# A change to a kernel

A Trainium2 kernel in Tile. Each change is traced through the code before it is run; then its result is given, and at the end why.

## The inputs

From the reference program:

~~~python
kernel_name = 'mk_gnn_ffn_d1_gnn_r16_0bcf02'
def setup_inputs(seed: int=0):
    np.random.seed(seed)
    _w = jnp.asarray
    def _rec_inputs():
        import jax
        import jax.numpy as jnp
        _gk = jax.random.key(seed)
        x = -0.0002117 + 1 * jax.random.normal(jax.random.fold_in(_gk, 1), (6250, 256), jnp.float32)
        _s = jax.random.randint(jax.random.fold_in(_gk, 2), (50000,), 0, 6250, jnp.int32)
        _d = jax.random.randint(jax.random.fold_in(_gk, 3), (50000,), 0, 6250, jnp.int32)
        _loop = jnp.arange(6250, dtype=jnp.int32)
        src = jnp.concatenate([_s, _d, _loop])
        dst = jnp.concatenate([_d, _s, _loop])
        _o = jnp.argsort(dst, stable=True)
        src = src[_o]
        dst = dst[_o]
        return (x, src, dst)
    x, src, dst = _rec_inputs()
    def _L0_gnn_setup():
        import jax, jax.numpy as jnp
        import numpy as np
        N_NODES = 6250
        N_EDGES = 100000
        IN_FEATS = 256
        OUT_FEATS = 256
        key = jax.random.key(seed)
        k1, k2, k3, k4, k5, k6 = jax.random.split(key, 6)
        h = jax.random.normal(k1, (N_NODES, IN_FEATS), dtype=jnp.float32)
        norm = jax.random.uniform(k2, (N_NODES, 1), dtype=jnp.float32)
        W = jax.random.normal(k3, (OUT_FEATS, IN_FEATS), dtype=jnp.float32) * (1.0 / np.sqrt(IN_FEATS))
        b = jax.random.normal(k4, (OUT_FEATS,), dtype=jnp.float32) * 0.01
        src = jax.random.randint(k5, (N_EDGES,), 0, N_NODES, dtype=jnp.int32)
        dst = jax.random.randint(k6, (N_EDGES,), 0, N_NODES, dtype=jnp.int32)
        return {'h': h, 'norm': norm, 'W': W, 'b': b, 'src': src, 'dst': dst}
    _L0_gnn_all = _L0_gnn_setup()
    _L0_gnn_in = {k: v for k, v in _L0_gnn_all.items() if k in ('W', 'b')}
    del _L0_gnn_all
    def _L0_ffn_setup():
        import jax, jax.numpy as jnp
        import numpy as np
        B, S, D, H, E, K = (8, 512, 256, 1024, 8, 2)
        key = jax.random.key(seed)
        ks = jax.random.split(key, 7)
        s_in = 1.0 / np.sqrt(D)
        s_hid = 1.0 / np.sqrt(H)
        return {'x': jax.random.normal(ks[0], (B, S, D), dtype=jnp.float32), 'Wg': jax.random.uniform(ks[1], (E, D), jnp.float32, -s_in, s_in), 'bg': jax.random.uniform(ks[2], (E,), jnp.float32, -s_in, s_in), 'W1': jax.random.uniform(ks[3], (E, H, D), jnp.float32, -s_in, s_in), 'b1': jax.random.uniform(ks[4], (E, H), jnp.float32, -s_in, s_in), 'W2': jax.random.uniform(ks[5], (E, D, H), jnp.float32, -s_hid, s_hid), 'b2': jax.random.uniform(ks[6], (E, D), jnp.float32, -s_hid, s_hid)}
    _L0_ffn_all = _L0_ffn_setup()
    _L0_ffn_in = {k: v for k, v in _L0_ffn_all.items() if k in ('Wg', 'bg', 'W1', 'b1', 'W2', 'b2')}
    del _L0_ffn_all
    return {'x': x, 'src': src, 'dst': dst, 'L0_gnn_W': _L0_gnn_in['W'], 'L0_gnn_b': _L0_gnn_in['b'], 'L0_ffn_Wg': _L0_ffn_in['Wg'], 'L0_ffn_bg': _L0_ffn_in['bg'], 'L0_ffn_W1': _L0_ffn_in['W1'], 'L0_ffn_b1': _L0_ffn_in['b1'], 'L0_ffn_W2': _L0_ffn_in['W2'], 'L0_ffn_b2': _L0_ffn_in['b2']}
~~~

## The kernel

This version passes the check below. Parts that the changes do not touch are left out, as marked.

~~~python
from contextlib import ExitStack
import concourse.bass as bass
import concourse.tile as tile
from concourse import mybir
from concourse._compat import with_exitstack
F32 = mybir.dt.float32
BF16 = mybir.dt.bfloat16
F16 = mybir.dt.float16
I32 = mybir.dt.int32
U32 = mybir.dt.uint32
SP = mybir.EngineType.SP
ACT = mybir.EngineType.Activation
AF = mybir.ActivationFunctionType
OP = mybir.AluOpType
PSUM = bass.MemoryType.PSUM
DRAM = bass.MemoryType.DRAM
P = 128
N = 6250
NT = 49
NP = NT * P
LAST = N - (NT - 1) * P
D = 256
E = 106250
NC = 831
PADS = NC * P - E
NE = 8
H = 1024
HB = H // P
EPS = 1e-5
FT = 256
CAP = 27 * FT
# ... lines 32 to 57 stand in the diff
ANY_HC = 16
ANY_LAG = 8
ANY_STEPS = (2 * N + NE * (FT - 1)) // FT
def ranges():
    found = []
    for c in range(NC):
# ... lines 64 to 66 left out
        lo = next(n for n in range(N) if 17 * (n + 1) + off(n + 1) > c * P)
        hi = max(n for n in range(lo, min(N, lo + 400)) if 17 * n - off(n) <= c * P + P - 1)
        found.append((lo, hi))
    return found
def windows():
    found = []
    for c, (lo, hi) in enumerate(ranges()):
        if not found or hi >= found[-1][0] + P:
            found.append((min(lo // Q * Q, NP - P), []))
        assert found[-1][0] <= lo and hi < found[-1][0] + P
        found[-1][1].append(c)
    assert all(a[0] < b[0] for a, b in zip(found, found[1:])) and found[-1][0] % P == 0
    return found
WINDOWS = windows()
# ... lines 81 to 87 stand in the diff
        t, p = divmod(n0, P)
        n = min({0: 128, 64: 64}.get(p, 32), n1 - n0)
        parts.append((t, p, p + n))
        n0 += n
    return parts
class Shared:
    pass
def root(nc, pool, y, v, shape):
    r = pool.tile(shape, F32, name="rs")
    nc.scalar.activation(r, v, AF.Sqrt)
    nc.vector.reciprocal(y, r)
    s = pool.tile(shape, F32, name="rs2")
    nc.vector.tensor_mul(s, y, y)
    nc.vector.tensor_mul(s, s, v)
    nc.vector.tensor_scalar(s, s, -0.5, 1.5, op0=OP.mult, op1=OP.add)
    nc.vector.tensor_mul(y, y, s)
@with_exitstack
def in_order(ctx: ExitStack, tc: tile.TileContext, g: Shared, srcT, dstT, low):
    nc = tc.nc
    dram = ctx.enter_context(tc.tile_pool(name="fdram", bufs=1, space=DRAM))
    table = dram.tile([NP, 2 * D], F16, name="ftable")
    hq = dram.tile([NE * P, CAP, 2], F32, name="fhq")
    yq = dram.tile([P + USUAL * FT, D], F32, name="fyq")
    keep = ctx.enter_context(tc.tile_pool(name="fkeep", bufs=1))
# ... lines 112 to 115 left out
    below = keep.tile([P, P], BF16, name="below")
    every = keep.tile([P, P], BF16, name="every")
# ... lines 118 to 120 left out
    at = keep.tile([P, NT, 2], F32, name="at")
    bounds = keep.tile([P, NT, 2], F32, name="bounds")
# ... lines 123 to 125 left out
    filled = keep.tile([P, NE], F32, name="filled")
# ... lines 127 to 129 left out
    ordered = keep.tile([P, 2 * P + SLOTS, 2], F32, name="ordered")
    most = keep.tile([P, NE], F32, name="most")
# ... lines 132 to 134 left out
    with (tc.manual_schedule(), tc.tile_pool(name="fdeg", bufs=2) as deg,
          tc.tile_pool(name="fdegp", bufs=1, space=PSUM) as degp):
        dst = deg.tile([P, NC], I32, name="dst", bufs=1)
        nc.sync.dma_start(dst, dstT)
        base = deg.tile([P, NC], I32, name="base", bufs=1)
        nc.scalar.dma_start(base, low)
        for t in range(0, NT, GROUP):
            full = min(GROUP, NT - 1 - t)
# ... lines 143 to 148 left out
        nc.sync.dma_start(gbs, g.gb.to_broadcast([P, D]))
        nc.scalar.dma_start(wg, g.Wg.rearrange("(k p) e -> p k e", p=P))
        nc.scalar.dma_start(bgs, g.bg.to_broadcast([P, NE]))
        nc.gpsimd.iota(g.col_i, pattern=[[1, 2 * P]], base=0, channel_multiplier=0)
        nc.gpsimd.iota(g.jp, pattern=[[1, P]], base=0, channel_multiplier=-1)
        nc.gpsimd.iota(g.pid_i, pattern=[[0, 1]], base=0, channel_multiplier=1)
        nc.vector.memset(g.blank, 0.0)
# ... lines 156 to 162 stand in the diff
        rel = deg.tile([P, NC], I32, name="rel", bufs=1)
        nc.vector.tensor_sub(rel, dst, base)
        part2 = deg.tile([P, NC], I32, name="part2", bufs=1)
        nc.vector.tensor_scalar(part2, rel, 15, None, op0=OP.bitwise_and)
        lo = deg.tile([P, NC], BF16, name="lo", bufs=1)
        nc.scalar.activation(lo, part2, AF.Copy)
        part = deg.tile([P, NC], I32, name="part", bufs=1)
        nc.vector.tensor_scalar(part, rel, 4, None, op0=OP.arith_shift_right)
        hi = deg.tile([P, NC], BF16, name="hi", bufs=1)
        nc.scalar.activation(hi, part, AF.Copy)
        nc.scalar.activation(g.rel, rel, AF.Copy)
# ... lines 174 to 181 stand in the diff
        t0 = 0
        for step, t1 in DONE:
            nc.gpsimd.memset(bounds[:, t0:t1, :], float(P + (step + 1) * FT))
            t0 = t1
        nc.gpsimd.memset(every, 1.0)
        nc.gpsimd.memset(ordered, 0.0)
        nc.gpsimd.memset(most, 0.0)
        for key, held in keeps.items():
# ... lines 190 to 196 stand in the diff
        c16 = deg.tile([16, 2, NT, 8], F16, name="c16", bufs=1)
        cut = deg.tile([P, 2, NT], F32, name="cut", bufs=1)
        def look(n):
            nonlocal seen
# ... lines 201 to 225 stand in the diff
            count = counts.pop(k).rearrange("l (t h) -> l t h", h=8)
            nc.vector.tensor_copy(c16[:, 0, t0:t1, :], count)
            nc.vector.tensor_sub(c16[:, 1, t0:t1, :], count, c16[:, 0, t0:t1, :])
        pds, cols = {}, {}
        def degrees(k0, k1):
            t0, t1 = k0 * GROUP, k1 * GROUP
            pds[k0] = degp.tile([P, t1 - t0], F32, name="pd")
            for h in range(8):
                for i in range(2):
                    nc.tensor.matmul(pds[k0], fold[:, h, :], c16[:, i, t0:t1, h],
                                     start=(h + i == 0), stop=(h + i == 8))
        def moments(k0, k1):
            t0, t1 = k0 * GROUP, k1 * GROUP
            n = t1 - t0
            v = deg.tile([P, 2, n], F32, name="v")
            nc.vector.tensor_scalar(v[:, 1], pds.pop(k0), 1.0, None, op0=OP.max)
            twice = deg.tile([P, n], F32, name="twice")
            nc.vector.tensor_add(twice, st[:, t0:t1, 1], st[:, t0:t1, 4])
            apart = deg.tile([P, n], F32, name="apart")
            nc.vector.tensor_sub(apart, st[:, t0:t1, 1], st[:, t0:t1, 4])
            nc.vector.scalar_tensor_tensor(apart, apart, 0.25, apart, op0=OP.mult, op1=OP.mult)
            nc.vector.tensor_add(v[:, 0], st[:, t0:t1, 2], st[:, t0:t1, 5])
            nc.vector.scalar_tensor_tensor(v[:, 0], v[:, 0], 1.0 / D, apart, op0=OP.mult, op1=OP.add)
            nc.vector.tensor_scalar(v[:, 0], v[:, 0], EPS, None, op0=OP.add)
            r = deg.tile([P, 2, n], F32, name="rs")
            nc.scalar.activation(r, v, AF.Sqrt)
            cols[k0] = twice, v, r
        def columns(k0, k1):
            t0, t1 = k0 * GROUP, k1 * GROUP
            twice, v, r = cols.pop(k0)
            rt = deg.tile([P, 2, t1 - t0], F32, name="rt")
            nc.vector.reciprocal(rt, r)
            nc.vector.scalar_tensor_tensor(r, rt, -0.5, rt, op0=OP.mult, op1=OP.mult)
            nc.vector.tensor_mul(r, r, v)
            nc.vector.scalar_tensor_tensor(rt, r, 1.5, rt, op0=OP.add, op1=OP.mult)
            times, plus = cut[:, 0, t0:t1], cut[:, 1, t0:t1]
            nc.vector.scalar_tensor_tensor(times, rt[:, 0], UP, rt[:, 1], op0=OP.mult, op1=OP.mult)
            nc.vector.scalar_tensor_tensor(twice, twice, 0.5, times, op0=OP.mult, op1=OP.mult)
            nc.vector.scalar_tensor_tensor(plus, rt[:, 1], UP * SHIFT, twice, op0=OP.mult, op1=OP.subtract)
            nc.vector.tensor_scalar(g.norm[:, t0:t1], rt[:, 1], 1.0 / UP, None, op0=OP.mult)
        hf, tab = {}, {}
        def scaled(k):
            hf[k] = deg.tile([P, GROUP, D], F32, name="hf", bufs=3)
            for i in range(GROUP):
                t = k * GROUP + i
                if k >= SHARED and i >= 4:
                    nc.vector.tensor_scalar(hf[k][:, i, :], g.xr[:, t, :], cut[:, 0, t:t + 1], cut[:, 1, t:t + 1],
                                            op0=OP.mult, op1=OP.add)
                else:
                    nc.scalar.activation(hf[k][:, i, :], g.xr[:, t, :], AF.Identity, bias=cut[:, 1, t:t + 1],
                                         scale=cut[:, 0, t:t + 1])
# ... lines 277 to 327 stand in the diff
        nc.vector.tensor_scalar(below, g.jp, 0.0, None, op0=OP.is_gt)
        nc.vector.tensor_scalar(head, g.col_f[:, :NE], float(CAP), None, op0=OP.mult)
        nc.vector.tensor_copy(filled, head)
        nc.vector.tensor_copy(taken, head)
        nc.vector.tensor_scalar(valid, g.pid, float(LAST), None, op0=OP.is_lt)
        nc.vector.tensor_scalar(dump, valid, -float(2 * QR), float(2 * QR), op0=OP.mult, op1=OP.add)
    wts = ctx.enter_context(tc.tile_pool(name="fwts", bufs=3))
    work = ctx.enter_context(tc.tile_pool(name="fwork", bufs=2))
    psp = ctx.enter_context(tc.tile_pool(name="fpsp", bufs=2, space=PSUM))
    rowp = tc.tile_pool(name="frow", bufs=ROWS)
    rows, masks, sums = {}, {}, {}
    h2s, slots, columns_of = {}, {}, {}
# ... lines 340 to 343 left out
    def gather(c):
        rows[c] = rowpool.tile([P, 2 * D], F16, name="rows")
        nc.gpsimd.indirect_dma_start(
            out=rows[c], out_offset=None, in_=table[:, :],
            in_offset=bass.IndirectOffsetOnAxis(ap=g.src[:, c:c + 1], axis=0))
    def mask(c):
        masks[c] = work.tile([P, P], F16, name="mask", bufs=MASKS + 3)
        r = (P - BASE[c] % P) % P
        nc.vector.tensor_scalar(masks[c], g.col_b[:, r:r + P], g.rel[:, c:c + 1], None, op0=OP.is_equal)
    def add_up(c):
        w = WINDOW[c]
        chunks = WINDOWS[w][1]
        if c == chunks[0]:
            sums[w] = psp.tile([P, 2 * D], F32, name="ps")
        nc.tensor.matmul(sums[w], masks.pop(c), rows.pop(c), start=(c == chunks[0]), stop=(c == chunks[-1]))
    def centre():
        part = keep.tile([P, P], F32, name="part")
        nc.vector.memset(part, 1.0 / D)
        pm = psp.tile([P, D], F32, name="pt", bufs=1)
        for k in range(2):
            nc.tensor.matmul(pm, part, gw[:, k, :D], start=(k == 0), stop=(k == 1))
# ... lines 365 to 405 left out
        for step in range(USUAL - SHORT, USUAL):
# ... lines 407 to 427 left out
    def turn_sum(t):
        pt = psp.tile([P, 2, P], F32, name="pt", bufs=1)
# ... lines 430 to 437 left out
        pl = psp.tile([P, D + NE], F32, name="pt", bufs=1)
# ... lines 439 to 441 left out
    def route(t):
# ... lines 443 to 445 left out
        nc.vector.scalar_tensor_tensor(xt, pl[:, :D], g.norm[:, t:t + 1], xt, op0=OP.mult, op1=OP.add)
        score = work.tile([P, NE], F32, name="score")
        nc.vector.scalar_tensor_tensor(score, pl[:, D:], g.norm[:, t:t + 1], xg[:, t, :], op0=OP.mult, op1=OP.add)
        yield
# ... lines 450 to 454 left out
        nc.vector.tensor_scalar(v, mv[:, 1:2], EPS, None, op0=OP.add)
        yield
# ... lines 457 to 459 left out
        nc.vector.tensor_scalar(guess, half, -1.0, float(0x5f3759df), op0=OP.mult, op1=OP.add)
# ... lines 461 to 464 left out
        for i in range(3):
            if i == 1:
                yield
            nc.vector.tensor_scalar(r, rstd, rstd, vh, op0=OP.mult, op1=OP.mult)
            nc.vector.tensor_scalar(rstd, r, 1.5, rstd, op0=OP.add, op1=OP.mult)
        yield
        nc.vector.scalar_tensor_tensor(score, minus, mv[:, 0:1], score, op0=OP.mult, op1=OP.add)
        sc = work.tile([P, NE], F32, name="sc")
        nc.vector.scalar_tensor_tensor(sc, score, rstd, bgs, op0=OP.mult, op1=OP.add)
# ... lines 474 to 476 left out
        nc.vector.max_index(ix, mx, sc)
        ixf = work.tile([P, 2], F32, name="ixf")
        nc.vector.tensor_copy(ixf, ix[:, 0:2])
        yield
        sel = work.tile([P, 2, NE], F32, name="sel")
        for j in range(2):
# ... lines 483 to 491 stand in the diff
            nc.vector.tensor_scalar(front, front, valid, None, op0=OP.mult)
        ex = work.tile([P, 1], F32, name="ex")
        nc.vector.tensor_sub(ex, mx[:, 1:2], mx[:, 0:1])
        nc.scalar.activation(ex, ex, AF.Exp)
        yield
        for _ in range(LATE[t]):
# ... lines 498 to 509 stand in the diff
        nc.vector.reciprocal(pr[:, 0:1], pr[:, 1:2])
        nc.vector.tensor_mul(pr[:, 1:2], ex, pr[:, 0:1])
        col = work.tile([1, 2, NE], I32, name="col")
        nc.vector.tensor_sub(col[:, 0], filled[0:1, :], head[0:1, :])
        columns_of[t] = col
# ... lines 515 to 529 stand in the diff
        slots[t] = work.tile([P, 2 * P], F32, name="slots", bufs=1)
        nc.vector.tensor_scalar(slots[t], g.places, slotf[:, 0:1], None, op0=OP.is_equal)
        nc.vector.scalar_tensor_tensor(slots[t], g.places, slotf[:, 1:2], slots[t], op0=OP.is_equal, op1=OP.add)
        yield
        sort(t)
        yield
        posf = pos[:, t, :]
        for j in range(2):
            nc.vector.scalar_tensor_tensor(scr, sel[:, j], 1.0, place, op0=OP.mult, op1=OP.mult,
                                           accum_out=posf[:, j:j + 1])
        if t == NT - 1:
            nc.vector.tensor_scalar(posf, posf, dump, None, op0=OP.add)
        nc.vector.tensor_scalar(at[:, t, :], posf, float(LATER), None, op0=OP.add)
        if t == NT - 1:
            nc.vector.tensor_scalar(at[:, t, :], at[:, t, :], valid, None, op0=OP.mult)
# ... lines 545 to 547 left out
    def sort(t):
        px = psp.tile([P, 2, 2 * P], F32, name="px", bufs=1)
# ... lines 550 to 552 left out
    def send(t):
        col = columns_of.pop(t)
        why = "a queue never holds more than all nodes, nor a tile more than two rows for each"
        to = nc.values_load_multi_w_load_instructions(
            col[:, 0], engines=(SP,), min_val=0, max_val=CAP - SLOTS, skip_runtime_bounds_check_because=why)[1]
        of = nc.values_load_multi_w_load_instructions(
            col[:, 1], engines=(SP,), min_val=0, max_val=2 * P, skip_runtime_bounds_check_because=why)[1]
        for e in range(NE):
            nc.sync.dma_start(hq[e * P:(e + 1) * P, bass.ds(to[e], SLOTS), :], ordered[:, bass.ds(of[e], SLOTS), :])
# ... lines 562 to 568 stand in the diff
        nc.vector.tensor_sub(left, filled, taken)
        lm = work.tile([P, NE], F32, name="lm")
        nc.vector.max(lm, left)
        li = work.tile([P, NE], U32, name="li")
        nc.vector.max_index(li, lm, left)
        lf = work.tile([P, 1], F32, name="lf")
        nc.vector.tensor_copy(lf, li[:, 0:1])
        yield
        which = work.tile([P, NE], F32, name="which")
        nc.vector.tensor_scalar(which, g.col_f[:, :NE], lf, None, op0=OP.is_equal)
        upto = work.tile([P, NE], F32, name="upto")
        nc.vector.scalar_tensor_tensor(upto, taken, float(n), filled, op0=OP.add, op1=OP.min)
        assert seen == placed
        first = work.tile([P, NE], F32, name="first")
        nc.vector.scalar_tensor_tensor(first, upto, -float(n), head, op0=OP.add, op1=OP.max)
        yield
        of = work.tile([P, 3], F32, name="of")
        scr = work.tile([P, NE], F32, name="scr")
        for i, v in enumerate((first, taken, upto)):
            nc.vector.scalar_tensor_tensor(scr, which, 1.0, v, op0=OP.mult, op1=OP.mult, accum_out=of[:, i:i + 1])
        go = work.tile([P, 2], I32, name="go", bufs=5)
        nc.vector.tensor_scalar(go[:, 0:1], lf, float(P), None, op0=OP.mult)
        nc.vector.scalar_tensor_tensor(go[:, 1:2], lf, -float(CAP), of[:, 0:1], op0=OP.mult, op1=OP.add)
        steps[step] = dict(go=go, known=seen)
        yield
        more = work.tile([P, NE], F32, name="more")
        nc.vector.tensor_sub(more, upto, taken)
        nc.vector.tensor_mul(more, more, which)
        nc.vector.tensor_add(taken, taken, more)
        assert known >= seen
        to = work.tile([P, 1], F32, name="to")
        nc.vector.tensor_scalar(to, of[:, 0:1], -1.0, float(P + step * FT - LATER), op0=OP.mult, op1=OP.add)
        mine = work.tile([P, NT, 2], F32, name="mine")
# ... lines 602 to 607 stand in the diff
        f["w1"] = wts.tile([P, W1C], F32, name="w1")
        nc.sync.dma_start(f["w1"], g.W1[bass.ds(f["we"], P), :])
    def load_rows(step):
        f = steps[step]
        assert sent >= f["known"]
        col = nc.values_load(f["go"][0:1, 1:2], engines=(SP,), min_val=0, max_val=CAP - FT)
        f["xT"] = work.tile([P, FT, 2], F32, name="xT", bufs=4)
        n = rows_of(step)
        nc.sync.dma_start(f["xT"][:, :n, :], hq[bass.ds(f["we"], P), bass.ds(col, n), :])
# ... lines 617 to 620 left out
    def fetch(step):
        for _ in choose(step):
            yield
            if step in steps and "w1" not in steps[step]:
                load_first(step)
        while sent < steps[step]["known"]:
            yield
        load_rows(step)
        load_second(step)
    def up(step, b):
# ... lines 631 to 633 left out
        if b == 0:
            f["hid"] = work.tile([P, HB, FT], F32, name="hid")
        if b % 2 == 0:
            f["ph"] = psp.tile([P, 2, FT], F32, name="ph")
# ... lines 638 to 649 left out
            f["py"] = psp.tile([P, D], F32, name="py")
        for b in (2 * (i % 4), 2 * (i % 4) + 1):
            nc.tensor.matmul(f["py"], f["hid"][:, b, a * P:(a + 1) * P], f["w2"][:, b * D:(b + 1) * D],
                             start=(b == 0), stop=(b == HB - 1))
        if i % 4 == 3:
            y = work.tile([P, D], F32, name="y", bufs=4)
            nc.vector.tensor_add(y, f["py"], f["w2"][:, HB * D:])
# ... lines 657 to 663 left out
    def plan_at(s, fn, *args):
        tasks.setdefault(s, []).append((fn, args))
    def run(parts):
        for _ in parts:
            pass
    def in_parts(s, fn, *args):
        def part(s):
            if next(parts, True) is None:
                tasks.setdefault(s + 1, []).insert(0, (part, (s + 1,)))
        parts = fn(*args)
        plan_at(s, part, s)
    earliest = {}
    for t in range(NT):
        s = FINAL[t] + 1
        plan_at(s + 4, turn_sum, t)
        plan_at(s + 7, linear, t)
        in_parts(s + 8, route, t)
        s += LATE[t]
        for i, step in enumerate(k for k, tile in enumerate(FOLLOWS) if tile == t):
            in_parts(s + 17 + 4 * i, fetch, step)
# ... lines 684 to 691 left out
    plan_at(30, clear_results)
    chosen = loaded1 = loaded2 = len(FOLLOWS)
    all_sent = FINAL[NT - 1] + 1 + 22
    cur = 0
    done = 0
    def results(t0, t1, bound):
# ... lines 698 to 704 stand in the diff
        free_order(r, [w for step, w in writes if step > upto], "rows of later steps aren't read")
        reads.append(r)
        return t, j, yb
    def add_in(t, j, yb):
        nc.vector.scalar_tensor_tensor(g.xr[:, t, :], yb, prob[:, t, j:j + 1], g.xr[:, t, :],
                                       op0=OP.mult, op1=OP.add)
    def store(t0, t1, engine=None):
        engine = engine or nc.scalar
        full = min(t1, NT - 1)
        if full > t0:
            engine.dma_start(g.out[t0 * P:full * P, :].rearrange("(t p) d -> p t d", p=P), g.xr[:, t0:full, :])
        if t1 == NT:
            engine.dma_start(g.out[(NT - 1) * P:N, :], g.xr[:LAST, NT - 1, :])
    def next_piece(s):
        nonlocal cur, done
        step = done
        if step >= USUAL or "xT" not in steps.get(step, {}) or s < earliest.get(step, 0):
# ... lines 722 to 727 left out
        if cur == HB + 4 * rows_of(step) // P:
            done += 1
            cur = 0
    with tc.manual_schedule():
        with rowp as rowpool:
# ... lines 733 to 736 left out
            for s in range(NC):
                if s + AHEAD < NC:
                    gather(s + AHEAD)
                if s + MASKS < NC:
                    mask(s + MASKS)
                add_up(s)
                for fn, args in tasks.pop(s, []):
                    fn(*args)
                next_piece(s)
                if s % 4 == 0 and earliest.get(done + 1, NC) <= s:
                    next_piece(s)
        with tc.tile_pool(name="ftail", bufs=2) as pool:
# ... lines 749 to 754 stand in the diff
            def take():
                nonlocal got, stored
                t, j, yb = pend.pop(0)[1]
                add_in(t, j, yb)
                got += 1
# ... lines 760 to 765 stand in the diff
                if s > all_sent:
# ... lines 767 to 772 stand in the diff
                    if loaded1 < min(chosen, done + (cur >= HB) + 3):
                        load_first(loaded1)
                        load_rows(loaded1)
                        loaded1 += 1
                was = done
# ... lines 778 to 809 stand in the diff
            for t, j, yb in last:
                add_in(t, j, yb)
                if j:
                    store(t, t + 1, nc.sync if t % 2 else nc.scalar)
@with_exitstack
def any_order(ctx: ExitStack, tc: tile.TileContext, g: Shared, dstT):
    nc = tc.nc
    consts = ctx.enter_context(tc.tile_pool(name="aconsts", bufs=1))
    src, xr, norm = g.src, g.xr, g.norm
    gW, gb, Wg, bg, W1, W2, out = g.gW, g.gb, g.Wg, g.bg, g.W1, g.W2, g.out
    dram = ctx.enter_context(tc.tile_pool(name="adram", bufs=1, space=DRAM))
    table = dram.tile([NP, D], F32, name="table")
    hq = dram.tile([QR + P, D], F32, name="hq")
    yq = dram.tile([ANY_STEPS * FT, D], F32, name="yq")
    sums = [dram.tile([NP + P, D], F32, name=f"sums{k}") for k in range(COPIES)]
    dst = consts.tile([P, NC], I32, name="dst")
    nc.sync.dma_start(dst, dstT)
    for t in range(0, NT, GROUP):
        full = min(GROUP, NT - 1 - t)
# ... lines 829 to 831 left out
    jp = consts.tile([P, P], I32, name="jp")
    nc.gpsimd.iota(jp, pattern=[[1, P]], base=0, channel_multiplier=-1)
    col_i = consts.tile([P, P], I32, name="col_i")
    nc.gpsimd.iota(col_i, pattern=[[1, P]], base=0, channel_multiplier=0)
    spare_i = consts.tile([P, 1], I32, name="spare_i")
    nc.gpsimd.iota(spare_i, pattern=[[0, 1]], base=NP, channel_multiplier=1)
    ident = consts.tile([P, P], F32, name="ident")
    nc.vector.tensor_scalar(ident, jp, 0.0, None, op0=OP.is_equal)
    before = consts.tile([P, P], F32, name="before")
    nc.vector.tensor_scalar(before, jp, 0.0, None, op0=OP.is_lt)
    col_f = consts.tile([P, P], F32, name="col_f")
    nc.vector.tensor_copy(col_f, col_i)
    col_b = consts.tile([P, P], BF16, name="col_b")
    nc.vector.tensor_copy(col_b, col_i)
    spare = consts.tile([P, 1], F32, name="spare")
    nc.vector.tensor_copy(spare, spare_i)
    below = consts.tile([P, P], BF16, name="below")
    nc.vector.tensor_scalar(below, jp, 0.0, None, op0=OP.is_gt)
    every = consts.tile([P, P], BF16, name="every")
    nc.vector.memset(every, 1.0)
    ones = consts.tile([1, P], F32, name="ones")
# ... lines 853 to 879 left out
    with (tc.tile_pool(name="adeg", bufs=2) as deg, tc.tile_pool(name="alin", bufs=2) as lin,
          tc.tile_pool(name="adegp", bufs=1, space=PSUM) as degp,
          tc.tile_pool(name="alinp", bufs=2, space=PSUM) as linp):
        zero = deg.tile([P, 10, D], F32, name="zero", bufs=1)
# ... lines 884 to 887 left out
        part = deg.tile([P, NC], I32, name="part", bufs=1)
        hi = deg.tile([P, NC], BF16, name="hi", bufs=1)
        nc.vector.tensor_scalar(part, dst, 7, None, op0=OP.arith_shift_right)
        nc.vector.tensor_copy(hi, part)
        part2 = deg.tile([P, NC], I32, name="part2", bufs=1)
        lo = deg.tile([P, NC], BF16, name="lo", bufs=1)
        nc.vector.tensor_scalar(part2, dst, P - 1, None, op0=OP.bitwise_and)
        nc.vector.tensor_copy(lo, part2)
        count = degp.tile([P, NT], F32, name="count")
        for c0 in range(0, NC, ANY_HC):
            n = min(ANY_HC, NC - c0)
            ol = deg.tile([P, ANY_HC, P], BF16, name="ol")
            nc.vector.tensor_tensor(ol[:, :n, :], col_b[:, None, :].to_broadcast([P, n, P]),
                                    lo[:, c0:c0 + n].unsqueeze(2).to_broadcast([P, n, P]), op=OP.is_equal)
            oh = deg.tile([P, ANY_HC, NT], BF16, name="oh")
# ... lines 903 to 907 left out
        nc.vector.tensor_scalar(degs, count, 1.0, None, op0=OP.max)
        rsqrt(deg, norm, degs, [P, NT])
        for t0 in range(0, NT, 7):
            mv, rstd = layernorm_stats(lin, range(t0, t0 + 7), 7)
            y = lin.tile([P, 7, D], F32, name="y")
            for i in range(7):
                h = normalise(lin, t0 + i, i, mv, rstd)
                pt = linp.tile([P, 2, P], F32, name="pt")
# ... lines 916 to 919 left out
                py = linp.tile([P, D], F32, name="py")
# ... lines 921 to 925 left out
    with (tc.tile_pool(name="aedge", bufs=4) as edge,
          tc.tile_pool(name="aedgep", bufs=3, space=PSUM) as edgep):
        dstf = edge.tile([P, NC], F32, name="dstf", bufs=1)
        nc.vector.tensor_copy(dstf, dst)
        rows, same, index = {}, {}, {}
# ... lines 931 to 935 left out
        def compare(c0, n):
# ... lines 937 to 941 left out
            scr = edge.tile([P, P], F32, name="scr")
# ... lines 943 to 947 left out
            first = edge.tile([P, 4], F32, name="first")
# ... lines 949 to 976 left out
    keep = ctx.enter_context(tc.tile_pool(name="akeep", bufs=1))
    work = ctx.enter_context(tc.tile_pool(name="awork", bufs=2))
    ffnp = ctx.enter_context(tc.tile_pool(name="affnp", bufs=2, space=PSUM))
# ... lines 980 to 987 left out
    filled = keep.tile([P, NE], F32, name="filled")
# ... lines 989 to 998 left out
    blank = keep.tile([P, 2 * FT // P, D], F32, name="blank")
# ... lines 1000 to 1006 left out
    def mix(tiles):
# ... lines 1008 to 1023 left out
        for i, t in enumerate(tiles):
            nc.vector.tensor_scalar(h2[:, i, :], xr[:, t, :], mv[:, i, 0:1], rstd[:, i:i + 1],
                                    op0=OP.subtract, op1=OP.mult)
            pt = ffnp.tile([P, 2, P], F32, name="pt")
# ... lines 1028 to 1031 left out
            pg = ffnp.tile([P, NE], F32, name="pt")
# ... lines 1033 to 1049 left out
        sel = work.tile([P, 2, n, NE], F32, name="sel")
# ... lines 1051 to 1055 left out
        both = work.tile([P, n, NE], BF16, name="both")
        nc.vector.tensor_add(both, sel[:, 0], sel[:, 1])
        pp = ffnp.tile([P, 2, n, NE], F32, name="pt")
        nc.tensor.matmul(pp[:, 0], below, both, start=True, stop=True)
        nc.tensor.matmul(pp[:, 1], every, both, start=True, stop=True)
        place = work.tile([P, n, NE], F32, name="place")
# ... lines 1062 to 1065 left out
        scr = work.tile([P, NE], F32, name="scr")
# ... lines 1067 to 1074 left out
        part = work.tile([P, n, 2], I32, name="part")
# ... lines 1076 to 1087 left out
    def choose(step):
# ... lines 1089 to 1099 left out
        scr = work.tile([P, NE], F32, name="scr")
        nc.vector.scalar_tensor_tensor(scr, which, 1.0, taken, op0=OP.mult, op1=OP.mult, accum_out=rowf)
        nc.vector.scalar_tensor_tensor(taken, which, float(FT), taken, op0=OP.mult, op1=OP.add)
# ... lines 1103 to 1141 left out
            py = ffnp.tile([P, D], F32, name="py")
# ... lines 1143 to 1150 left out
    done = started = 0
    def advance(upto):
        nonlocal pending, done, started
        while done < upto:
            while started < min(upto, done + 2):
                fetched.append(fetch(started))
                started += 1
            f = fetched.pop(0)
            hid = up(*f)
            if pending is not None:
                down(*pending)
            pending = (*f, hid)
            done += 1
    for k, tiles in enumerate(groups):
# ... lines 1165 to 1167 left out
        advance(min(ANY_STEPS, max(0, tiles[-1] + 1 - ANY_LAG)) if k + 1 < len(groups) else ANY_STEPS)
    down(*pending)
    nc.vector.tensor_add(within, within, start)
    for k, tiles in enumerate(groups):
        for t in tiles:
            for j in range(2):
                yb = work.tile([P, D], F32, name="yb", bufs=6)
                ixs = work.tile([P, 1], I32, name="ixs", bufs=4)
                nc.vector.tensor_copy(ixs, within[:, t, j:j + 1])
                nc.gpsimd.indirect_dma_start(
                    out=yb, out_offset=None, in_=yq[:, :],
                    in_offset=bass.IndirectOffsetOnAxis(ap=ixs, axis=0))
                nc.vector.scalar_tensor_tensor(xr[:, t, :], yb, prob[:, t, j:j + 1], xr[:, t, :],
                                               op0=OP.mult, op1=OP.add)
        t0, t1 = tiles[0], tiles[-1] + 1
        full = min(t1, NT - 1)
        if full > t0:
            nc.sync.dma_start(out[t0 * P:full * P, :].rearrange("(t p) d -> p t d", p=P), xr[:, t0:full, :])
        if t1 == NT:
            nc.sync.dma_start(out[(NT - 1) * P:N, :], xr[:LAST, NT - 1, :])
@with_exitstack
def gnn_ffn(ctx: ExitStack, tc: tile.TileContext, x, srcT, dstT, low, gW, gb, Wg, bg, W1, W2, out):
# ... lines 1190 to 1192 left out
    consts = ctx.enter_context(tc.tile_pool(name="consts", bufs=1))
    g.rel = consts.tile([P, NC], F32, name="rel")
    g.src = consts.tile([P, NC], I32, name="src")
    g.jp = consts.tile([P, P], I32, name="jp")
    g.col_i = consts.tile([P, 2 * P], I32, name="col_i")
    g.pid_i = consts.tile([P, 1], I32, name="pid_i")
    g.ident = consts.tile([P, P], F32, name="ident")
    g.col_b = consts.tile([P, 2 * P], BF16, name="col_b")
    g.col_f = consts.tile([P, NT], F32, name="col_f")
# ... lines 1202 to 1208 stand in the diff
    g.outside = consts.tile([P, 1], F32, name="outside")
    g.bad = consts.tile([1, 1], I32, name="bad")
    in_order(tc, g, srcT, dstT, low)
    with tc.If(nc.values_load(g.bad[0:1, 0:1], min_val=0, max_val=1) == 1):
        any_order(tc, g, dstT)
def kernel(x, src, dst, L0_gnn_W, L0_gnn_b, L0_ffn_Wg, L0_ffn_bg, L0_ffn_W1, L0_ffn_b1, L0_ffn_W2, L0_ffn_b2):
# ... lines 1215 to 1217 left out
    def edges(v, pad):
        return np.ascontiguousarray(np.concatenate([np.asarray(v), pad]).reshape(NC, P).T)
    pad_src = np.zeros(PADS, np.int32)
    pad_dst = np.arange(NP + P - PADS, NP + P, dtype=np.int32)
    arrays = {
# ... lines 1223 to 1225 left out
        "low": np.ascontiguousarray(np.tile(np.asarray(BASE, np.int32)[None, :], (P, 1))),
# ... lines 1227 to 1230 left out
        "W1": np.ascontiguousarray(np.concatenate([
            np.asarray(L0_ffn_W1).transpose(0, 2, 1).reshape(NE, 2, P, H).transpose(0, 2, 1, 3).reshape(NE * P, 2 * H),
            np.asarray(L0_ffn_b1).reshape(NE, HB, P).transpose(0, 2, 1).reshape(NE * P, HB)], axis=1)),
        "W2": np.ascontiguousarray(np.concatenate([
            np.asarray(L0_ffn_W2).transpose(0, 2, 1).reshape(NE, HB, P, D).transpose(0, 2, 1, 3).reshape(NE * P, HB * D),
            np.repeat(np.asarray(L0_ffn_b2), P, axis=0)], axis=1)),
    }
    nc = bacc.Bacc("TRN2", target_bir_lowering=False, num_devices=1)
    args = [nc.dram_tensor(f"in_{n}", a.shape, mybir.dt.from_np(a.dtype), kind="ExternalInput").ap()
            for n, a in arrays.items()]
    args.append(nc.dram_tensor("out", (N, D), F32, kind="ExternalOutput").ap())
# ... lines 1242 to 1245 left out
~~~

## The check

Each version is built for the chip and then run in the instruction-level simulator with its race detector on. The run must end, and the outputs must be finite and agree with the reference within bounds. A version can fail by a data race, a semaphore race, a deadlock, NaN or inf, wrong values, a read of memory that it has not written, or a refusal by the build. The simulator fills memory that was never written with NaN and refuses most reads of bytes that still belong to an earlier tile. Tile gives a tile its slot at its first write; tiles of one tag take their slots in the order in which the code first writes them, while other ready work may be reordered; a deadlock over slots is found when the kernel is built. The race detector takes semaphore waits and drains, with what follows from them, as order. Queue order serves between TensorE's matmuls and transposes, except in the row-tile case below; on another engine it does not order a compute instruction's write after an earlier compute instruction's read, whatever the distance. It also counts as data races, when nothing orders them, two engines on one PSUM bank and 32-partition quadrant, reads included; two matmuls from different row tiles of one tiling mode into one bank and quadrant; and two Pool instructions in which different Q7 cores both read or both write the same 16 partitions, the cores being counted from each operand's start partition. A wait on an engine's compute instruction covers its earlier compute instructions. Most reads of SBUF or PSUM bytes last written under another tensor's name are refused, padding included.

## Change 1, to the kernel above

~~~diff
--- before.py
+++ after.py
@@ -32,26 +32,24 @@
 QR = NE * CAP
 SLOTS = 64
 FIRST_STEP = 3
-EXTRA = (42, 44, 46)
+EXTRA = (19,)
 FOLLOWS = [t for t in range(FIRST_STEP, NT) for _ in range(1 + (t in EXTRA))]
-USUAL = len(FOLLOWS) + 7
-SHORT = 4
+USUAL = len(FOLLOWS) + 9
+SHORT = 5
 W1C = 2 * H + HB
 W2C = HB * D + D
 Q = 32
 SPREAD = 4.0
 AHEAD = 6
 UP = 2.0 ** 11
+WAITING = 20
 MASKS = 6
 ROWS = 24
-HC = 64
 GROUP = 7
-SETS = ((0, 1), (1, 3), (3, 5), (5, 7))
 SHARED = 3
-APART = 5
 SHIFT = 1.0 / 16
-DONE = ((40, 29), (42, 33), (43, 34), (44, 35), (45, 36), (46, 38), (47, 39), (48, 40), (49, 41), (50, 42),
-        (51, 44), (52, 45), (53, 46), (54, 47), (USUAL - 1, NT))
+DONE = ((40, 31), (42, 33), (44, 34), (45, 35), (46, 37), (47, 38), (48, 39), (49, 40), (50, 42), (51, 43),
+        (52, 44), (53, 45), (54, 46), (USUAL - 1, NT))
 LATER = 1 << 17
 COPIES = 3
 ANY_AHEAD = 12
@@ -81,7 +79,8 @@
 WINDOW = [w for w, (n0, chunks) in enumerate(WINDOWS) for c in chunks]
 BASE = [WINDOWS[w][0] for w in WINDOW]
 FINAL = [max(chunks[-1] for n0, chunks in WINDOWS if n0 < (t + 1) * P) for t in range(NT)]
-LATE = [(3 if FINAL[t + 1] - FINAL[t] == 9 else 2) if t < NT - 2 else 0 for t in range(NT)]
+LATE = [next(n for n in (2, 0, 1, 3) if not 7 + n <= FINAL[t + 1] - FINAL[t] <= 12 + n) if t < NT - 1 else 0
+        for t in range(NT)]
 def pieces(n0, n1):
     parts = []
     while n0 < n1:
@@ -156,7 +155,6 @@
         wrapped = deg.tile([P, 2 * P], I32, name="wrapped", bufs=1)
         nc.vector.tensor_scalar(wrapped, g.col_i, P - 1, None, op0=OP.bitwise_and)
         nc.vector.tensor_copy(g.col_b, wrapped)
-        nc.vector.tensor_copy(g.sixteen, g.col_b[:, :16].unsqueeze(2).to_broadcast([P, 16, HC]))
         for h in range(8):
             nc.vector.tensor_scalar(g.fold[:, h, :], g.jp[0:16, :], float(16 * h), None, op0=OP.is_equal)
         nc.vector.tensor_copy(g.col_f, g.col_i[:, :NT])
@@ -174,8 +172,8 @@
         zero = deg.tile([P, FT * D // P], F32, name="zero", bufs=1)
         nc.gpsimd.memset(zero, 0.0)
         for e in range(NE):
-            nc.gpsimd.dma_start(hq[e * P:(e + 1) * P, 0:FT, :].rearrange("p n k -> p (n k)"), zero)
-        nc.gpsimd.dma_start(yq[0:P, :], zero[:, :D])
+            nc.sync.dma_start(hq[e * P:(e + 1) * P, 0:FT, :].rearrange("p n k -> p (n k)"), zero)
+        nc.sync.dma_start(yq[0:P, :], zero[:, :D])
         nc.gpsimd.memset(zeros, 0.0)
         nc.gpsimd.memset(pos, -1.0)
         nc.gpsimd.memset(at, float(LATER))
@@ -190,7 +188,7 @@
             nc.gpsimd.memset(held, 1.0)
             for t, p0, p1 in pieces(key[0], key[0] + key[1]):
                 nc.gpsimd.memset(held[p0:p1, :], 0.0)
-        sixteen, blank, fold = g.sixteen, g.blank, g.fold
+        blank, fold = g.blank, g.fold
         st = deg.tile([P, NT, 6], F32, name="st", bufs=1)
         seen = 0
         counts = {}
@@ -201,25 +199,25 @@
             for t in range(seen, min(seen + n, NT)):
                 nc.vector.bn_stats(st[:, t, :], g.xr[:, t, :])
             seen = min(seen + n, NT)
-        def tally(c0, n):
-            ol = deg.tile([P, 16, HC], BF16, name="ol")
-            nc.vector.tensor_tensor(ol[:, :, :n], sixteen[:, :, :n],
-                                    lo[:, None, c0:c0 + n].to_broadcast([P, 16, n]), op=OP.is_equal)
-            oh = deg.tile([P, 8, HC], BF16, name="oh")
-            nc.vector.tensor_tensor(oh[:, :, :n], sixteen[:, :8, :n],
-                                    hi[:, None, c0:c0 + n].to_broadcast([P, 8, n]), op=OP.is_equal)
-            for i in range(n):
-                first = BASE[c0 + i] // 16
+        ol = deg.tile([P, 16, NC], BF16, name="ol", bufs=1)
+        oh = deg.tile([P, 8, NC], BF16, name="oh", bufs=1)
+        def ones(c0, c1):
+            for v, part in ((ol, lo), (oh, hi)):
+                for i in range(v.shape[1]):
+                    nc.vector.tensor_scalar(v[:, i, c0:c1], part[:, c0:c1], float(i), None, op0=OP.is_equal)
+        def tally(c0, c1):
+            for c in range(c0, c1):
+                first = BASE[c] // 16
                 u = first
                 while u < first + 8:
                     k = u // (GROUP * 8)
                     v = min(first + 8, (k + 1) * GROUP * 8)
                     if k not in counts:
-                        counts[k] = degp.tile([16, GROUP * 8], F32, name="count", bufs=2)
+                        counts[k] = degp.tile([16, GROUP * 8], F32, name="count", bufs=3)
                         nc.tensor.matmul(counts[k], blank[:, 0:16], blank, start=True, stop=False)
                     nc.tensor.matmul(counts[k][:, u - k * GROUP * 8:v - k * GROUP * 8],
-                                     ol[:, :, i], oh[:, u - first:v - first, i],
-                                     start=False, stop=(c0 + i == FINAL[k * GROUP + GROUP - 1]))
+                                     ol[:, :, c], oh[:, u - first:v - first, c],
+                                     start=False, stop=(c == FINAL[k * GROUP + GROUP - 1]))
                     u = v
         def counted(k):
             t0, t1 = k * GROUP, (k + 1) * GROUP
@@ -277,51 +275,57 @@
             tab[k] = deg.tile([P, GROUP, 2 * D], F16, name="tab", bufs=3)
             nc.scalar.activation(tab[k][:, :, 0:D], hf[k], AF.Copy)
         def rest(k, a=0, b=GROUP):
-            engine = nc.gpsimd if k < APART else nc.vector
-            engine.tensor_sub(tab[k][:, a:b, D:2 * D], hf[k][:, a:b, :], tab[k][:, a:b, 0:D])
+            nc.vector.tensor_sub(tab[k][:, a:b, D:2 * D], hf[k][:, a:b, :], tab[k][:, a:b, 0:D])
         def stored(k, a=0, b=GROUP):
             nc.sync.dma_start(table[(k * GROUP + a) * P:(k * GROUP + b) * P, :].rearrange("(t p) d -> p t d", p=P),
                               tab[k][:, a:b, :])
-        todo = []
-        tallied = 0
-        sets = list(SETS)
-        waiting = []
-        def next_set():
-            k0, k1 = sets.pop(0)
+        def last_parts(k, parts=((0, GROUP),)):
+            for a, b in parts:
+                rest(k, a, b)
+                stored(k, a, b)
+        def fold_counts(k0, k1):
+            for k in range(k0, k1):
+                counted(k)
             degrees(k0, k1)
-            at_once = 1 if not sets else len(todo)
-            todo[at_once:at_once] = [lambda: moments(k0, k1), lambda: columns(k0, k1)]
-            for k in range(k0, k1):
-                todo.append(lambda k=k: advance(k))
-        def advance(k):
-            scaled(k)
-            if waiting:
-                j = waiting.pop(0)
-                rest(j)
-                stored(j)
-            waiting.append(k)
-        for c0 in range(0, NC, HC):
-            tally(c0, min(HC, NC - c0))
-            if todo:
-                todo.pop(0)()
-            look(7 if c0 == 0 else 4)
-            if todo and len(todo) > 3:
-                todo.pop(0)()
-            while FINAL[tallied * GROUP + GROUP - 1] < c0:
-                counted(tallied)
-                tallied += 1
-                if tallied == sets[0][1]:
-                    next_set()
-        while sets:
-            counted(tallied)
-            tallied += 1
-            if tallied == sets[0][1]:
-                next_set()
-        while todo:
-            todo.pop(0)()
-        for a, b in ((0, 4), (4, GROUP)):
-            rest(waiting[0], a, b)
-            stored(waiting[0], a, b)
+        ones(0, 256)
+        look(7)
+        ones(256, NC)
+        tally(0, 256)
+        fold_counts(0, 1)
+        moments(0, 1)
+        look(4)
+        columns(0, 1)
+        scaled(0)
+        tally(256, 460)
+        look(10)
+        fold_counts(1, 3)
+        moments(1, 3)
+        look(4)
+        columns(1, 3)
+        scaled(1)
+        scaled(2)
+        last_parts(0)
+        tally(460, 730)
+        look(10)
+        fold_counts(3, 5)
+        last_parts(1)
+        moments(3, 5)
+        look(7)
+        columns(3, 5)
+        scaled(3)
+        scaled(4)
+        tally(730, NC)
+        last_parts(2)
+        look(7)
+        fold_counts(5, 7)
+        moments(5, 7)
+        columns(5, 7)
+        scaled(5)
+        scaled(6)
+        last_parts(3)
+        last_parts(4)
+        last_parts(5)
+        last_parts(6, ((0, 4), (4, GROUP)))
         nc.vector.tensor_scalar(g.ident, g.jp, 0.0, None, op0=OP.is_equal)
         nc.vector.tensor_copy(g.pid, g.pid_i)
         nc.vector.tensor_copy(g.places, g.col_i)
@@ -483,9 +487,9 @@
             nc.vector.tensor_scalar(sel[:, j], g.col_f[:, :NE], ixf[:, j:j + 1], None, op0=OP.is_equal)
         if t == NT - 1:
             nc.vector.tensor_scalar(sel, sel, valid, None, op0=OP.mult)
-        both = work.tile([P, NE], BF16, name="both")
-        nc.vector.tensor_add(both, sel[:, 0], sel[:, 1])
-        front = work.tile([P, NE], BF16, name="front")
+        both = work.tile([P, 2, NE], BF16, name="both")
+        nc.vector.tensor_add(both[:, 0], sel[:, 0], sel[:, 1])
+        front = both[:, 1]
         nc.vector.tensor_scalar(front, g.col_f[:, :NE], ixf[:, 0:1], None, op0=OP.is_gt)
         nc.vector.scalar_tensor_tensor(front, g.col_f[:, :NE], ixf[:, 1:2], front, op0=OP.is_gt, op1=OP.add)
         if t == NT - 1:
@@ -498,12 +502,9 @@
             yield
         h2s[t] = work.tile([P, D], F32, name="h2", bufs=3)
         nc.vector.tensor_scalar(h2s[t], xt, mv[:, 0:1], rstd, op0=OP.subtract, op1=OP.mult)
-        pp = psp.tile([P, 4, NE], F32, name="pt", bufs=1)
-        nc.tensor.matmul(pp[:, 0], below, both, start=True, stop=True)
-        nc.tensor.matmul(pp[:, 1], below, both, start=True, stop=False)
-        nc.tensor.matmul(pp[:, 1], every, front, start=False, stop=True)
-        nc.tensor.matmul(pp[:, 2], every, both, start=True, stop=True)
-        nc.tensor.matmul(pp[:, 3], every, front, start=True, stop=True)
+        pp = psp.tile([P, 3, NE], F32, name="pt", bufs=1)
+        nc.tensor.matmul(pp[:, 0], below, both[:, 0], start=True, stop=True)
+        nc.tensor.matmul(pp[:, 1:3], every, both, start=True, stop=True)
         yield
         pr = prob[:, t, :]
         nc.vector.tensor_scalar(pr[:, 1:2], ex, 1.0, None, op0=OP.add)
@@ -515,15 +516,18 @@
         yield
         place = work.tile([P, NE], F32, name="place")
         nc.vector.tensor_add(place, pp[:, 0], filled)
-        nc.vector.tensor_add(filled, pp[:, 2], filled)
-        nc.vector.tensor_max(most, pp[:, 2], most)
+        local = work.tile([P, NE], F32, name="local")
+        nc.vector.tensor_sub(local, pp[:, 2], filled)
+        nc.vector.tensor_add(local, local, place)
+        nc.vector.tensor_add(filled, pp[:, 1], filled)
+        nc.vector.tensor_max(most, pp[:, 1], most)
         placed += 1
         scr = work.tile([P, NE], F32, name="scr")
         slotf = work.tile([P, 2], F32, name="slotf")
         for j in range(2):
-            nc.vector.scalar_tensor_tensor(scr, sel[:, j], 1.0, pp[:, 1], op0=OP.mult, op1=OP.mult,
+            nc.vector.scalar_tensor_tensor(scr, sel[:, j], 1.0, local, op0=OP.mult, op1=OP.mult,
                                            accum_out=slotf[:, j:j + 1])
-        nc.vector.tensor_copy(col[:, 1], pp[0:1, 3])
+        nc.vector.tensor_copy(col[:, 1], pp[0:1, 2])
         if t == NT - 1:
             nc.vector.tensor_scalar(slotf, slotf, dump, None, op0=OP.add)
         yield
@@ -562,7 +566,9 @@
     steps = {}
     def rows_of(step):
         return P if USUAL - SHORT <= step < USUAL else FT
+    sought = 0
     def choose(step):
+        nonlocal sought
         n = rows_of(step)
         seen = placed
         left = work.tile([P, NE], F32, name="left")
@@ -602,6 +608,8 @@
         nc.vector.tensor_scalar(mine, pos, of[:, 1:2], None, op0=OP.is_ge)
         nc.vector.scalar_tensor_tensor(mine, pos, of[:, 2:3], mine, op0=OP.is_lt, op1=OP.mult)
         nc.vector.scalar_tensor_tensor(at, mine, to, at, op0=OP.mult, op1=OP.add)
+        assert sought == step
+        sought += 1
     def load_first(step):
         f = steps[step]
         f["we"] = nc.values_load(f["go"][0:1, 0:1], engines=(SP,), min_val=0, max_val=(NE - 1) * P)
@@ -698,7 +706,7 @@
         nc.vector.scalar_tensor_tensor(rowat[:, t0:t1, :], at[:, t0:t1, :], bound, at[:, t0:t1, :],
                                        op0=OP.is_lt, op1=OP.mult)
     def read_back(pool, where, t, j, upto=USUAL - 1):
-        yb = pool.tile([P, D], F32, name="yb", bufs=12)
+        yb = pool.tile([P, D], F32, name="yb", bufs=WAITING)
         r = nc.gpsimd.indirect_dma_start(
             out=yb, out_offset=None, in_=yq[0:P + (upto + 1) * FT, :],
             in_offset=bass.IndirectOffsetOnAxis(ap=where[:, t, j:j + 1], axis=0))
@@ -749,6 +757,7 @@
             s = NC
             pend = []
             plan = list(DONE)
+            found = list(DONE)
             got = asked = allowed = stored = 0
             latest = 0
             since = {}
@@ -760,6 +769,30 @@
                 if got == 2 * stored + 11:
                     store(stored, stored + 4, nc.gpsimd)
                     stored += 4
+            def find():
+                while found and sought > found[0][0]:
+                    step, t1 = found.pop(0)
+                    results(DONE[-len(found) - 2][1] if len(found) + 1 < len(DONE) else 0, t1,
+                            float(P + (step + 1) * FT))
+            def flag():
+                late = work.tile([P, NT, 2], F32, name="late", bufs=1)
+                missed = work.tile([P, 2], F32, name="missed")
+                nc.vector.tensor_tensor(late, at, bounds, op=OP.is_ge)
+                nc.vector.tensor_reduce(missed[:, 0:1], late, op=OP.add, axis=mybir.AxisListType.XY)
+                nc.vector.tensor_reduce(missed[:, 1:2], most, op=OP.max, axis=mybir.AxisListType.X)
+                nc.vector.tensor_scalar(missed[:, 1:2], missed[:, 1:2], float(SLOTS), None, op0=OP.is_gt)
+                nc.vector.tensor_add(missed[:, 0:1], missed[:, 0:1], missed[:, 1:2])
+                nc.vector.tensor_add(missed[:, 0:1], missed[:, 0:1], g.outside)
+                ones = work.tile([P, 1], F32, name="ones")
+                nc.vector.memset(ones, 1.0)
+                for _ in range(8):
+                    yield
+                pm = psp.tile([1, 1], F32, name="pt", bufs=1)
+                nc.tensor.matmul(pm, missed[:, 0:1], ones, start=True, stop=True)
+                for _ in range(4):
+                    yield
+                nc.vector.tensor_scalar(g.bad, pm, 1.0, None, op0=OP.min)
+            flagged = None
             while done < USUAL or tasks or len(plan) > 1 or asked < 2 * allowed or pend:
                 for fn, args in tasks.pop(s, []):
                     fn(*args)
@@ -767,6 +800,9 @@
                     if chosen < min(USUAL, done + 4):
                         run(choose(chosen))
                         chosen += 1
+                    elif chosen == USUAL and flagged is None:
+                        flagged = True
+                        in_parts(s + 1, flag)
                     if loaded2 < min(loaded1, done + 3):
                         load_second(loaded2)
                         loaded2 += 1
@@ -778,32 +814,16 @@
                 next_piece(s)
                 if done > was:
                     since[was] = s
-                if len(plan) > 1 and done > plan[0][0] and s >= since.get(plan[0][0], 0) + 6 \
+                find()
+                if len(plan) > 1 and done > plan[0][0] and s >= since.get(plan[0][0], 0) + 4 \
                         and asked == 2 * allowed:
-                    step, t1 = plan.pop(0)
-                    results(allowed, t1, float(P + (step + 1) * FT))
-                    allowed = t1
-                    latest = step
+                    latest, allowed = plan.pop(0)
                 if asked < 2 * allowed and s % (4 if s > all_sent else 2):
                     pend.append((s, read_back(pool, rowat, asked // 2, asked % 2, latest)))
                     asked += 1
-                if pend and (done == USUAL or len(pend) > 10 or s >= pend[0][0] + 8):
+                if pend and (done == USUAL or len(pend) == WAITING - 1 or s >= pend[0][0] + 14):
                     take()
                 s += 1
-            results(allowed, NT, float(P + USUAL * FT))
-            late = work.tile([P, NT, 2], F32, name="late", bufs=1)
-            missed = work.tile([P, 2], F32, name="missed")
-            nc.vector.tensor_tensor(late, at, bounds, op=OP.is_ge)
-            nc.vector.tensor_reduce(missed[:, 0:1], late, op=OP.add, axis=mybir.AxisListType.XY)
-            nc.vector.tensor_reduce(missed[:, 1:2], most, op=OP.max, axis=mybir.AxisListType.X)
-            nc.vector.tensor_scalar(missed[:, 1:2], missed[:, 1:2], float(SLOTS), None, op0=OP.is_gt)
-            nc.vector.tensor_add(missed[:, 0:1], missed[:, 0:1], missed[:, 1:2])
-            nc.vector.tensor_add(missed[:, 0:1], missed[:, 0:1], g.outside)
-            ones = work.tile([P, 1], F32, name="ones")
-            nc.vector.memset(ones, 1.0)
-            pm = psp.tile([1, 1], F32, name="pt", bufs=1)
-            nc.tensor.matmul(pm, missed[:, 0:1], ones, start=True, stop=True)
-            nc.vector.tensor_scalar(g.bad, pm, 1.0, None, op0=OP.min)
             last = [read_back(pool, rowat, t, j) for t in range(allowed, NT) for j in range(2)]
             if stored < allowed:
                 store(stored, allowed, nc.sync)
@@ -1202,7 +1222,6 @@
     g.pid = consts.tile([P, 1], F32, name="pid")
     g.norm = consts.tile([P, NT], F32, name="norm")
     g.xr = consts.tile([P, NT, D], F32, name="xr")
-    g.sixteen = consts.tile([P, 16, HC], BF16, name="sixteen")
     g.blank = consts.tile([P, GROUP * 8], BF16, name="blank")
     g.fold = consts.tile([16, 8, P], F16, name="fold")
     g.places = consts.tile([P, 2 * P], F32, name="places")
~~~

### Trace

1. The hunks, in order.
   - Constants: `EXTRA` has one entry, so `FOLLOWS` has 46+1 = 47 entries. `USUAL` = 56, `SHORT` = 5, `WAITING` = 20, and `DONE` has 14 entries. `HC`, `SETS` and `APART` go.
   - `LATE` gets a new rule.
   - `g.sixteen` goes, along with its copy.
   - The zero DMAs to `hq` and `yq` move from the gpsimd queue to the sync queue.
   - `tally` is replaced by `ones` plus `tally`: `ol` [P,16,831] and `oh` [P,8,831], bf16, one buffer each. `count` goes from 2 to 3 PSUM buffers.
   - `rest` always runs on VectorE. The work loop becomes a straight list of calls over `hf` and `tab`, 3 buffers each.
   - `both` becomes [P,2,NE], with `front` its second half. `pp` shrinks to 3 columns and `local` is new.
   - `choose` counts `sought`.
   - `yb` has 20 buffers. `find` and `flag` replace the tail block, and `take` runs later.

2. Zero DMAs. `zero` is memset by gpsimd and read by sync. That is a cross-engine dependence on a tile, which Tile tracks and gives a semaphore. It closes.

3. `ones`. `for i in range(v.shape[1])` writes `v[:, i, c0:c1]` with 0 or 1 from `lo` and `hi`. `ones(0, 256)` and `ones(256, NC)` together cover columns 0 to 830 and all 16 and 8 rows. `tally` reads `ol[:, :, c]` only after both calls. All bytes are written, under the same names. The stationary operand is [P,16] with a step of 831 elements, far below the 16-bit step limit that the Trainium skill's SBUF page gives. It is legal.

4. Space. `ol` is 26592 bytes and `oh` 13296; the old pairs took 8192 and `sixteen` 2048. The growth is about 29 KiB, but the total depends on left-out lines and cannot be formed.

5. Routing sums. The old `pp[:,1]` was below·both + every·front and `pp[:,2]` was every·both. The new matmul writes every·both to `pp[:,1]` and every·front to `pp[:,2]`. `local = pp2 - filled + place`, with `place = pp0 + filled`, gives pp2 + pp0, the same value. `filled` is read before it is updated. The counts are small integers in fp32. `col[:, 1]` takes `pp[0:1, 2]`, as the old index 3 did. The last tile masks `front` by `valid` in place, and `sel` is masked before `both`. The values hold.

6. `find`. `DONE` has 14 entries. After the first pop `len(found)` is 13, the test 14 < 14 is false, and t0 = 0. After the second it is 12 and `DONE[-14][1]` = 31. After the last it is 0 and `DONE[-2][1]` = 46. The ranges join up. `results` now runs when `sought > step`, that is, when `at` already holds that step's update; later steps only give rows at or beyond the bound. In the loop a tile is read back only after its plan entry pops, which needs `done` above that step, so `rowat` is written first. `flag` starts once `chosen == USUAL`, after every `choose`.

7. `yb` slots. `pend` is taken when its length is 19, so at most 19 wait against 20 buffers. In the tail `allowed` is 46, leaving 3 tiles × 2 = 6 reads. It closes.

8. `count` slots. `tally(0, 256)`: chunk 255 lies near node 255·128/17 ≈ 1920, unit 120, so groups 0, 1 and 2 (56 units each) are open: three. `fold_counts(0, 1)` frees group 0. `tally(256, 460)`: chunk 459 lies near node 3456, unit at most 216, plus 8 is 224, so group 3 is the highest; groups 1, 2 and 3 are open: three. `fold_counts(1, 3)` frees 1 and 2. `tally(460, 730)`: chunk 729 lies near node 5489, less a spread of some tens and up to a window. Group 6 begins at node 336·16 = 5376, and a base above 5248 reaches it. Groups 3, 4, 5 and 6 are open, four against `bufs=3`, before `fold_counts(3, 5)` in the code. Does this block? The group 6 matmul waits on TensorE for `counted(3)`, which stands later in the code but on VectorE. Were only each engine's own order fixed, VectorE could reach `counted(3)` and free the slot; were the whole code order fixed, this already blocks. It stays open, and depends on the scheduling mode.

9. `hf` slots, by hand. `scaled(k)` makes `hf[k]` and `tab[k]`; `rest(k)` reads both, and `stored(k)` reads `tab[k]`.
   - `scaled(0)`, `scaled(1)`, `scaled(2)`: slots 0, 1, 2 taken. `last_parts(0)` frees one.
   - `last_parts(1)`, then `scaled(3)`, `scaled(4)`: groups 2, 3, 4 live, three.
   - `last_parts(2)`: groups 3, 4 live. `scaled(5)`: groups 3, 4, 5 live, three.
   - `scaled(6)`: a fourth tile, whose slot must come from group 3. `last_parts(3)` stands after `scaled(6)`.

   The removed `advance` called `rest` on the previous group right after each `scaled`, so at most two were live. `bufs=3` was ample there.

10. Can other work free the slot? For `k = 6`, `if k >= SHARED and i >= 4` puts rows 4 to 6 of `hf[6]` on VectorE. The first write, row 0, is on ScalarE and waits for group 3's release. VectorE's rows 4 to 6 come before `rest(3)` in VectorE's own sequence, and they write the same unallocated tile. So `rest(3)`, which frees `hf[3]`, stands behind instructions that need `hf[3]` freed. Unlike step 8, the cycle exists even with only per-engine order fixed. The block is opened by `with (tc.manual_schedule(), ...`, whose name indicates that the code's order is kept. If ready work could still be lifted past blocked work, `rest(3)` could go first, since it needs only `hf[3]` and `tab[3]`, both written. The printed lines do not show that mode's exact rule.

11. `tab` slots. `tab[6]` needs `tab[3]`'s release, which needs `stored(3)` on sync after `rest(3)`. It waits behind the same cycle.

12. Remaining places, briefly. `moments` and `columns` hold `v`, `twice` and `rs` for one set at a time against two buffers. PSUM in this phase is three `count` banks and one `pd` bank, within eight, unless left-out lines add more. In `scaled` and `rest` no operand is in PSUM. `flag` uses tag `pt` with one buffer and reads it four iterations later; other `pt` users belong to tasks that end around `all_sent`, so it closes.

13. Weighing. The arithmetic of routing, `find` and `flag` comes out unchanged. The fault met first is in the phase before the edges: four `hf`/`tab` tiles are opened against three buffers, with the release of the oldest placed behind the fourth on VectorE, and a possible earlier case on `count`. Under the fixed order of `manual_schedule` the build should find a slot deadlock. The doubt is whether that mode lets `rest(3)` move ahead; otherwise a pass would follow, with the riskiest access `hf[6]` closed by that reordering. The forecast is a deadlock.

Verdict before the run: it deadlocks (chance of passing: 27 in 100).

### Result

The version deadlocked.

~~~text
DeadlockException: Deadlock detected!
Tile hf_1470 (needed by I-1475, InstTensorScalarPtr from kernel.py::270) is waiting for a slot of tag 'hf' (without tag= or offset=, a tile's tag is its name) of pool 'fdeg' (bufs=3); all of that tag's slots are held by hf_1288, hf_1298, hf_1460.
If the tiles on a line above must be live at the same time, raise bufs= for their tag or give some of them another tag.
  line 1261, in kernel: with tile.TileContext(nc) as tc:
~~~

## Trying a fix

Steps 9 and 10 found this fault: hf_1470 is `hf[6]`, hf_1288, hf_1298 and hf_1460 are groups 3, 4 and 5, and I-1475 is row 4 on VectorE. Releasing group 3 before `scaled(6)` also covers step 11's `tab`, without larger buffers.

~~~diff
--- before.py
+++ after.py
@@ -322,6 +322,6 @@
         columns(5, 7)
         scaled(5)
+        last_parts(3)
         scaled(6)
-        last_parts(3)
         last_parts(4)
         last_parts(5)
~~~

With `last_parts(3)` first, `rest(3)` and `stored(3)` need nothing of group 6, so both slots of group 3 come free; at most three groups are live. No space is added and no value changes. The message names no `count` tile although that fourth group came earlier, so step 8 is likely harmless. What remains is a fault that the stopped build hid, in the reworked tail; a pass is more likely. Chance of passing: 80 in 100.

The patched version passed the check.

The patched version passed and was not run on a chip. The run confirms that the moved call cures the fault for the check, with no order beyond what three slots need. It gives up only having `scaled(6)` queued ahead of `rest(3)`. The forecast's fourth `count` group rests, like step 8, on the left-out `off`. The pass covers the reworked tail only as part of the whole; no run tested that hunk alone.

## Why change 1 failed

The deciding rule is that a tile takes its slot at its first write, and that inside `tc.manual_schedule()` `rest(3)` is not lifted past an earlier, blocked VectorE instruction. The slot count comes from the code; the kept order is inferred from the block's name and the two results.

On a chip. The build stops while the instructions are being ordered, so no program exists and nothing reaches a chip.

The trace in hindsight. Steps 9 and 10 decided it, and step 13 drew the conclusion.

Step 4 is false: "the old pairs took 8192 and `sixteen` 2048" should read 6144 (`ol` 4096, `oh` 2048) and 2048. Its growth of "about 29 KiB" is then 31696 bytes, about 31 KiB.

The first result settles the doubt in steps 10 and 13: `rest(3)` does not move ahead. Step 8's `count` question ends without a block: the patched version keeps `tally(460, 730)` before `fold_counts(3, 5)` and is built, which fits an order fixed per engine only. That reading holds only if group 6 does open in that call, which rests on the left-out `off`. The `tab` wait of step 11 ends with the same repair.

To carry over. When a manually ordered pipeline is rewritten as a straight list of calls, count the live tiles of each tag at every first write. Where a new tile would exceed the tag's buffers, check that the instructions releasing the oldest one do not stand later, on the same engine, than a write of the new tile, and do not wait through another engine or queue for anything that stands behind such a write.
